# DLRM tower: division of the matmul-based embedding lookups between the Vector and Scalar engines, and the form of the Vector engine's one-hot instruction

A Trainium2 kernel in raw Bass, reviewed for correctness before it was run.

## The reference

~~~python
import numpy as np
import jax
import jax.numpy as jnp
def _softmax(x, axis=-1):
    return jax.nn.softmax(x, axis=axis)
def _gelu(x):
    return jax.nn.gelu(x, approximate=True)
def _silu(x):
    return jax.nn.silu(x)
def _sigmoid(x):
    return jax.nn.sigmoid(x)
def _layernorm(x, axis=-1, eps=1e-05):
    m = jnp.mean(x, axis=axis, keepdims=True)
    v = jnp.var(x, axis=axis, keepdims=True)
    return (x - m) / jnp.sqrt(v + eps)
def _scatter_add(tgt, idx, src, axis=0):
    return tgt.at[idx].add(src)
def _segment_sum(src, seg, n):
    return jax.ops.segment_sum(src, seg, n)
kernel_name = 'mk_dlrm_tower_d1_rec_r8_3a2b06'
def setup_inputs(seed: int=0):
    np.random.seed(seed)
    _w = jnp.asarray
    def _rec_inputs():
        import jax
        import jax.numpy as jnp
        _tk = jax.random.key(seed)
        ids = jnp.stack([jax.random.randint(jax.random.fold_in(_tk, 200 + f), (512,), 0, v, jnp.int32) for f, v in enumerate([1000, 12500, 1250, 1000, 12500, 1250, 1000, 125000, 12500, 1250, 1250, 1250, 1250, 12500, 1250, 1250, 12500, 12500, 1000, 1250, 12500, 1000, 1250, 12500, 1000, 1250])], axis=1)
        tbl_0 = 0.05 * jax.random.normal(jax.random.fold_in(_tk, 500 + 0), (1000, 128), jnp.float32)
        tbl_1 = 0.05 * jax.random.normal(jax.random.fold_in(_tk, 500 + 1), (12500, 128), jnp.float32)
        tbl_2 = 0.05 * jax.random.normal(jax.random.fold_in(_tk, 500 + 2), (1250, 128), jnp.float32)
        tbl_3 = 0.05 * jax.random.normal(jax.random.fold_in(_tk, 500 + 3), (1000, 128), jnp.float32)
        tbl_4 = 0.05 * jax.random.normal(jax.random.fold_in(_tk, 500 + 4), (12500, 128), jnp.float32)
        tbl_5 = 0.05 * jax.random.normal(jax.random.fold_in(_tk, 500 + 5), (1250, 128), jnp.float32)
        tbl_6 = 0.05 * jax.random.normal(jax.random.fold_in(_tk, 500 + 6), (1000, 128), jnp.float32)
        tbl_7 = 0.05 * jax.random.normal(jax.random.fold_in(_tk, 500 + 7), (125000, 128), jnp.float32)
        tbl_8 = 0.05 * jax.random.normal(jax.random.fold_in(_tk, 500 + 8), (12500, 128), jnp.float32)
        tbl_9 = 0.05 * jax.random.normal(jax.random.fold_in(_tk, 500 + 9), (1250, 128), jnp.float32)
        tbl_10 = 0.05 * jax.random.normal(jax.random.fold_in(_tk, 500 + 10), (1250, 128), jnp.float32)
        tbl_11 = 0.05 * jax.random.normal(jax.random.fold_in(_tk, 500 + 11), (1250, 128), jnp.float32)
        tbl_12 = 0.05 * jax.random.normal(jax.random.fold_in(_tk, 500 + 12), (1250, 128), jnp.float32)
        tbl_13 = 0.05 * jax.random.normal(jax.random.fold_in(_tk, 500 + 13), (12500, 128), jnp.float32)
        tbl_14 = 0.05 * jax.random.normal(jax.random.fold_in(_tk, 500 + 14), (1250, 128), jnp.float32)
        tbl_15 = 0.05 * jax.random.normal(jax.random.fold_in(_tk, 500 + 15), (1250, 128), jnp.float32)
        tbl_16 = 0.05 * jax.random.normal(jax.random.fold_in(_tk, 500 + 16), (12500, 128), jnp.float32)
        tbl_17 = 0.05 * jax.random.normal(jax.random.fold_in(_tk, 500 + 17), (12500, 128), jnp.float32)
        tbl_18 = 0.05 * jax.random.normal(jax.random.fold_in(_tk, 500 + 18), (1000, 128), jnp.float32)
        tbl_19 = 0.05 * jax.random.normal(jax.random.fold_in(_tk, 500 + 19), (1250, 128), jnp.float32)
        tbl_20 = 0.05 * jax.random.normal(jax.random.fold_in(_tk, 500 + 20), (12500, 128), jnp.float32)
        tbl_21 = 0.05 * jax.random.normal(jax.random.fold_in(_tk, 500 + 21), (1000, 128), jnp.float32)
        tbl_22 = 0.05 * jax.random.normal(jax.random.fold_in(_tk, 500 + 22), (1250, 128), jnp.float32)
        tbl_23 = 0.05 * jax.random.normal(jax.random.fold_in(_tk, 500 + 23), (12500, 128), jnp.float32)
        tbl_24 = 0.05 * jax.random.normal(jax.random.fold_in(_tk, 500 + 24), (1000, 128), jnp.float32)
        tbl_25 = 0.05 * jax.random.normal(jax.random.fold_in(_tk, 500 + 25), (1250, 128), jnp.float32)
        _rk = jax.random.fold_in(_tk, 7)
        r_dense_features = -0.000520686 + 1.00062 * jax.random.normal(jax.random.fold_in(_rk, 101), (512, 128), jnp.float32)
        W_top1 = 0.0405887 * jax.random.normal(jax.random.fold_in(_tk, 801), (607, 512), jnp.float32)
        W_top2 = 0.0441942 * jax.random.normal(jax.random.fold_in(_tk, 802), (512, 256), jnp.float32)
        W_top3 = 0.0625 * jax.random.normal(jax.random.fold_in(_tk, 803), (256, 1), jnp.float32)
        b_top1 = jnp.zeros((512,), jnp.float32)
        b_top2 = jnp.zeros((256,), jnp.float32)
        return (r_dense_features, ids, tbl_0, tbl_1, tbl_2, tbl_3, tbl_4, tbl_5, tbl_6, tbl_7, tbl_8, tbl_9, tbl_10, tbl_11, tbl_12, tbl_13, tbl_14, tbl_15, tbl_16, tbl_17, tbl_18, tbl_19, tbl_20, tbl_21, tbl_22, tbl_23, tbl_24, tbl_25, W_top1, b_top1, W_top2, b_top2, W_top3)
    r_dense_features, ids, tbl_0, tbl_1, tbl_2, tbl_3, tbl_4, tbl_5, tbl_6, tbl_7, tbl_8, tbl_9, tbl_10, tbl_11, tbl_12, tbl_13, tbl_14, tbl_15, tbl_16, tbl_17, tbl_18, tbl_19, tbl_20, tbl_21, tbl_22, tbl_23, tbl_24, tbl_25, W_top1, b_top1, W_top2, b_top2, W_top3 = _rec_inputs()
    def _L0_rec_setup():
        import jax, jax.numpy as jnp
        import numpy as np
        F = 26
        N = F + 1
        _TRIU_I, _TRIU_J = np.triu_indices(N, k=1)
        key = jax.random.key(seed)
        k1, k2 = jax.random.split(key)
        B, D = (2048, 128)
        dense_features = jax.random.normal(k1, (B, D), dtype=jnp.float32)
        sparse_features = jax.random.normal(k2, (B, F, D), dtype=jnp.float32)
        return {'dense_features': dense_features, 'sparse_features': sparse_features}
    _L0_rec_all = _L0_rec_setup()
    _L0_rec_in = {k: v for k, v in _L0_rec_all.items() if k in ()}
    del _L0_rec_all
    return {'r_dense_features': r_dense_features, 'ids': ids, 'tbl_0': tbl_0, 'tbl_1': tbl_1, 'tbl_2': tbl_2, 'tbl_3': tbl_3, 'tbl_4': tbl_4, 'tbl_5': tbl_5, 'tbl_6': tbl_6, 'tbl_7': tbl_7, 'tbl_8': tbl_8, 'tbl_9': tbl_9, 'tbl_10': tbl_10, 'tbl_11': tbl_11, 'tbl_12': tbl_12, 'tbl_13': tbl_13, 'tbl_14': tbl_14, 'tbl_15': tbl_15, 'tbl_16': tbl_16, 'tbl_17': tbl_17, 'tbl_18': tbl_18, 'tbl_19': tbl_19, 'tbl_20': tbl_20, 'tbl_21': tbl_21, 'tbl_22': tbl_22, 'tbl_23': tbl_23, 'tbl_24': tbl_24, 'tbl_25': tbl_25, 'W_top1': W_top1, 'b_top1': b_top1, 'W_top2': W_top2, 'b_top2': b_top2, 'W_top3': W_top3}
def reference(r_dense_features, ids, tbl_0, tbl_1, tbl_2, tbl_3, tbl_4, tbl_5, tbl_6, tbl_7, tbl_8, tbl_9, tbl_10, tbl_11, tbl_12, tbl_13, tbl_14, tbl_15, tbl_16, tbl_17, tbl_18, tbl_19, tbl_20, tbl_21, tbl_22, tbl_23, tbl_24, tbl_25, W_top1, b_top1, W_top2, b_top2, W_top3):
    import jax
    import jax.numpy as jnp
    def _L0_rec_ref(dense_features, sparse_features):
        import jax, jax.numpy as jnp
        import numpy as np
        F = 26
        N = F + 1
        _TRIU_I, _TRIU_J = np.triu_indices(N, k=1)
        combined = jnp.concatenate([dense_features[:, None, :], sparse_features], axis=1)
        interactions = jnp.einsum('bnd,bmd->bnm', combined, combined)
        interactions_flat = interactions[:, _TRIU_I, _TRIU_J]
        return jnp.concatenate([dense_features, interactions_flat], axis=1)
    e = jnp.stack([tbl_0[ids[:, 0]], tbl_1[ids[:, 1]], tbl_2[ids[:, 2]], tbl_3[ids[:, 3]], tbl_4[ids[:, 4]], tbl_5[ids[:, 5]], tbl_6[ids[:, 6]], tbl_7[ids[:, 7]], tbl_8[ids[:, 8]], tbl_9[ids[:, 9]], tbl_10[ids[:, 10]], tbl_11[ids[:, 11]], tbl_12[ids[:, 12]], tbl_13[ids[:, 13]], tbl_14[ids[:, 14]], tbl_15[ids[:, 15]], tbl_16[ids[:, 16]], tbl_17[ids[:, 17]], tbl_18[ids[:, 18]], tbl_19[ids[:, 19]], tbl_20[ids[:, 20]], tbl_21[ids[:, 21]], tbl_22[ids[:, 22]], tbl_23[ids[:, 23]], tbl_24[ids[:, 24]], tbl_25[ids[:, 25]]], axis=1)
    z = _L0_rec_ref(r_dense_features, e)
    z = z.reshape(z.shape[0], -1)
    h = jnp.concatenate([z, r_dense_features], axis=1)
    h = jnp.maximum(h @ W_top1 + b_top1, 0.0)
    h = jnp.maximum(h @ W_top2 + b_top2, 0.0)
    y = h @ W_top3
    return y
_drawn_inputs = setup_inputs
def setup_inputs(seed=0):
    import zlib
    import numpy as np
    out = dict(_drawn_inputs(seed))
    spreads = {'b_top1': (0.0, 0.1), 'b_top2': (0.0, 0.1)}
    factors = {}
    for name, (base, spread) in spreads.items():
        noise = np.random.default_rng([zlib.crc32(name.encode()), seed]).standard_normal(out[name].shape)
        drawn = base * np.exp(spread * noise) if base else spread * noise
        out[name] = jnp.asarray(drawn.astype(out[name].dtype))
    for name, factor in factors.items():
        out[name] = (out[name] * factor).astype(out[name].dtype)
    return out
~~~

## The kernel before

This version passed the check below.

~~~python
import numpy as np
import concourse.bass as bass
from concourse import mybir
from contextlib import ExitStack
FP32 = mybir.dt.float32
FP32R = mybir.dt.float32r
BF16 = mybir.dt.bfloat16
INT32 = mybir.dt.int32
UINT32 = mybir.dt.uint32
ACT = mybir.ActivationFunctionType
ALU = mybir.AluOpType
P = 128
B = 512
D = 128
TABLE_ROWS = [1000, 12500, 1250, 1000, 12500, 1250, 1000, 125000, 12500, 1250, 1250, 1250, 1250,
              12500, 1250, 1250, 12500, 12500, 1000, 1250, 12500, 1000, 1250, 12500, 1000, 1250]
TABLES = len(TABLE_ROWS)
N = TABLES + 1
NPAD = 32
H1, H2 = 512, 256
F1, F2 = H1 // P, H2 // P
PAIRS = N * (N - 1) // 2
TILES = B // P
QUADS = P // NPAD
LOOKUP_FROM = [0, 0, 0, 0, 0, 0, 1, 1, 2]
LOOKUPS = len(LOOKUP_FROM)
EARLY_LOOKUPS = LOOKUP_FROM.count(0)
BY_SIZE = sorted(range(TABLES), key=lambda f: TABLE_ROWS[f])
LOOKED_UP = BY_SIZE[:LOOKUPS]
GATHERED = sorted(BY_SIZE[LOOKUPS:])
SLOT_FEATURES = [f + 1 for f in LOOKED_UP] + [0] + [f + 1 for f in GATHERED]
DENSE_SLOT = LOOKUPS
FILL = 4
HALF = (N - 1) // 2
VECS = HALF + 1
VEC_SLOTS = -(-VECS // QUADS)
def gathered_slots(tile):
    return range(sum(first <= tile for first in LOOKUP_FROM), N)
def turn_fills(tile):
    slots = gathered_slots(tile)
    n = -(-len(slots) // FILL)
    return [range(max(slots.start, N - FILL * (n - k)), N - FILL * (n - k - 1)) for k in range(n)]
GATHERS = [(tile, slot) for tile in range(TILES) for slot in gathered_slots(tile) if slot != DENSE_SLOT]
GROUPS = P // QUADS
BANK = 512
GRAM_BANKS = 2
TURN_BANKS = 3
ROUND_GROUPS = 16
ROUNDS = GROUPS // ROUND_GROUPS
CHUNKS = [-(-TABLE_ROWS[f] // P) for f in LOOKED_UP]
CHUNKS_MAX = max(CHUNKS)
CHUNK_BASE = [sum(CHUNKS[:u]) for u in range(LOOKUPS + 1)]
TABLE_BUFS = 3
ONEHOT_MAX = max(n * (B - first * P) for n, first in zip(CHUNKS, LOOKUP_FROM))
WARM_UPS = 18
KEEP_WARM = 4
ACT_ROWS = 2 * NPAD
ACT_CHUNKS = 1
def dve_chunks(u):
    n = CHUNKS[u] - ACT_CHUNKS
    return [range(0, n // 2), range(n // 2, n)]
def chunk_rows(u, c):
    full = CHUNKS[u] - 1
    return P if c < full else TABLE_ROWS[LOOKED_UP[u]] - full * P
def chunk_row_ids():
    p = np.arange(P)
    columns = [p * (CHUNKS[u] - 1) + c if c < CHUNKS[u] - 1 else p + P * c
               for u in range(LOOKUPS) for c in range(CHUNKS[u])]
    return np.stack(columns, axis=1).astype(np.float32)
def pair_row(a, b):
    a, b = min(a, b), max(a, b)
    return D + a * N - a * (a + 1) // 2 + (b - a - 1)
def interaction_rows():
    rows = np.full((P, VEC_SLOTS), D + PAIRS + D)
    for t in range(VECS):
        for m in range(N):
            n = t if t < HALF and t < m <= t + HALF else t + HALF
            if m != n and m != t and (t < HALF or m < HALF):
                rows[(t % QUADS) * NPAD + m, t // QUADS] = pair_row(SLOT_FEATURES[n], SLOT_FEATURES[m])
    return rows
def schedule():
    steps = []
    def prepare(u):
        if u < LOOKUPS:
            steps.append(("prepare", u))
    def lookup(u):
        if u < LOOKUPS:
            steps.append(("lookup", u))
    def turns(tile, first, last):
        steps.extend(("turn", tile, k) for k in range(len(turn_fills(tile)))[first:last])
    def warm():
        steps.append(("warm", sum(kind == "gram" for kind, *_ in steps)))
    early = EARLY_LOOKUPS
    prepare(0)
    prepare(1)
    for k in range(max(early, len(turn_fills(0)))):
        if k < early:
            lookup(k)
            if k + 2 < early:
                prepare(k + 2)
        turns(0, k, k + 1)
        if k == early - 2:
            prepare(early)
    warm()
    steps.append(("gram", 0, 0))
    turns(1, 0, 1)
    steps.append(("gram", 0, 1))
    turns(1, 1, 2)
    prepare(early + 1)
    lookup(early)
    steps.append(("place", 0))
    turns(1, 2, 4)
    lookup(early + 1)
    turns(1, 4, None)
    prepare(early + 2)
    for tile in range(1, TILES - 1):
        warm()
        steps.append(("gram", tile, 0))
        turns(tile + 1, 0, 1)
        steps += [("layer1", tile - 1), ("relu1", tile - 1)]
        turns(tile + 1, 1, 2)
        steps += [("gram", tile, 1), ("layer2", tile - 1)]
        if tile == 1:
            lookup(early + 2)
        turns(tile + 1, 2, 3)
        steps.append(("place", tile))
        steps.append(("relu2", tile - 1))
        if tile == TILES - 2:
            steps += [("layer1", tile), ("relu1", tile)]
        turns(tile + 1, 3, None)
        steps += [("layer3", tile - 1), ("copy_y", tile - 1)]
    tile = TILES - 1
    warm()
    steps += [("gram", tile, 0), ("gram", tile, 1), ("layer2", tile - 1), ("place", tile),
              ("relu2", tile - 1), ("layer1", tile), ("relu1", tile), ("layer3", tile - 1), ("copy_y", tile - 1),
              ("layer2", tile), ("relu2", tile), ("layer3", tile), ("copy_y", tile)]
    return steps
def dlrm_tower(nc, dense, ids, lookup_ids, row_ids, tables, w1_pairs, w1_dense, w2, w3, b1, b2,
               ident, low_mask, out):
    ctx = ExitStack()
    with ctx:
        def sb(name, shape, dt=FP32):
            return ctx.enter_context(nc.sbuf_tensor(name, shape, dt))
        def pb(name, shape):
            return ctx.enter_context(nc.psum_tensor(name, shape, FP32))
        def sem(name):
            return ctx.enter_context(nc.semaphore(name))
        ids_sb = sb("ids_sb", [P, TILES, TABLES], INT32)
        dense_sb = sb("dense_sb", [P, TILES, D])
        rows_sb = sb("rows_sb", [P, len(GATHERS), D])
        table_sb = sb("table_sb", [P, TABLE_BUFS, CHUNKS_MAX, D])
        lookup_ids_sb = sb("lookup_ids_sb", [P, TABLE_BUFS, B], INT32)
        high_sb = sb("high_sb", [P, 2, CHUNKS_MAX, D], FP32R)
        low_sb = sb("low_sb", [P, 2, CHUNKS_MAX, D], FP32R)
        row_ids_sb = sb("row_ids_sb", [P, CHUNK_BASE[LOOKUPS]])
        onehot_sb = sb("onehot_sb", [P, 2, ONEHOT_MAX], FP32R)
        zeros_sb = sb("zeros_sb", [P, BANK], BF16)
        ident_sb = sb("ident_sb", [P, P])
        mask_sb = sb("mask_sb", [P, HALF], INT32)
        w1p_sb = sb("w1p_sb", [P, VEC_SLOTS, H1])
        w1d_sb = sb("w1d_sb", [P, 2, H1])
        w2_sb = sb("w2_sb", [P, F1, H2])
        w3_sb = sb("w3_sb", [P, F2])
        b1_sb = sb("b1_sb", [P, F1])
        b2_sb = sb("b2_sb", [P, F2])
        feats = sb("feats", [P, B, NPAD])
        vecs = sb("vecs", [P, 2, VECS, GROUPS])
        pairs = sb("pairs", [P, VEC_SLOTS, 2, P])
        h1_sb = sb("h1_sb", [P, F1, P])
        h2_sb = sb("h2_sb", [P, F2, P])
        y_sb = table_sb[0:1, 0, 0:B // D, :].rearrange("p c d -> p (c d)")
        turn_ps = [pb(f"turn_ps{i}", [P, FILL, P]) for i in range(TURN_BANKS)]
        gram_ps = [pb(f"gram_ps{i}", [P, BANK]) for i in range(GRAM_BANKS)]
        h1_ps = pb("h1_ps", [P, F1, P])
        place_ps = pb("place_ps", [P, VEC_SLOTS, P])
        tail_ps = pb("tail_ps", [P, BANK])
        h2_ps = tail_ps[:, 0:H2].rearrange("p (f b) -> p f b", f=F2)
        y_ps = tail_ps[0:1, H2:H2 + P]
        def h1_bank(tile, f):
            return turn_ps[0][:, 0, :] if (tile, f) == (TILES - 1, F1 - 1) else h1_ps[:, f, :]
        def h2_bank(tile, c):
            return turn_ps[1][:, 0, :] if (tile, c) == (TILES - 1, F2 - 1) else h2_ps[:, c, :]
        ids_loaded = sem("ids_loaded")
        ident_loaded = sem("ident_loaded")
        dense_loaded = sem("dense_loaded")
        mask_loaded = sem("mask_loaded")
        row_ids_loaded = sem("row_ids_loaded")
        lookup_ids_loaded = [sem(f"lookup_ids_loaded{u}") for u in range(LOOKUPS)]
        table_loaded = [[sem(f"table_loaded{u}_{part}") for part in range(2)] for u in range(LOOKUPS)]
        w1p_loaded = sem("w1p_loaded")
        w1d_loaded = sem("w1d_loaded")
        w2_loaded = sem("w2_loaded")
        small_loaded = sem("small_loaded")
        rows_gathered = [[sem(f"rows_gathered{t}_{k}") for k in range(len(turn_fills(t)))]
                         for t in range(TILES)]
        high_split = sem("high_split")
        low_split = sem("low_split")
        distance_made = sem("distance_made")
        onehot_dve = sem("onehot_dve")
        onehot_act = sem("onehot_act")
        chunk_used = sem("chunk_used")
        slots_zeroed = sem("slots_zeroed")
        zeros_made = sem("zeros_made")
        w1d_summed = sem("w1d_summed")
        turned = sem("turned")
        copied_act = sem("copied_act")
        copied_dve = sem("copied_dve")
        gram_done = sem("gram_done")
        high_taken = sem("high_taken")
        low_taken = sem("low_taken")
        place_done = sem("place_done")
        placed_act = sem("placed_act")
        placed_dve = sem("placed_dve")
        h1_done = sem("h1_done")
        h1_relu = sem("h1_relu")
        h2_done = sem("h2_done")
        h2_relu = sem("h2_relu")
        y_done = sem("y_done")
        y_copied = sem("y_copied")
        y_stored = sem("y_stored")
        def onehots(u, chunks):
            rows = B - LOOKUP_FROM[u] * P
            at = onehot_sb[:, u % 2, chunks[0] * rows:(chunks[-1] + 1) * rows]
            return at.rearrange("p (c b) -> p c b", b=rows)
        steps = schedule()
        fills = [step for step in steps if step[0] in ("lookup", "turn")]
        def copier(step):
            if step[0] == "lookup" or step[1] == 0:
                return "act"
            return "act" if step[2] % 2 else "dve"
        copied = {"act": copied_act, "dve": copied_dve}
        def copies(i, engine):
            return sum(copier(step) == engine for step in fills[:i])
        def wait_copied(engine, i):
            for name, copied_by in copied.items():
                if copies(i, name):
                    engine.wait_ge(copied_by, copies(i, name))
        def run(own):
            for kind, *args in steps:
                if kind in own:
                    own[kind](*args)
        def wait_filled(engine, i):
            if fills[i][0] == "lookup":
                engine.wait_ge(chunk_used, CHUNK_BASE[fills[i][1] + 1])
            else:
                engine.wait_ge(turned, sum(kind == "turn" for kind, *_ in fills[:i + 1]))
        block = ctx.enter_context(nc.Block())
        @block.sync
        def _(sp):
            def load_lookup(u):
                at, table, full = u % TABLE_BUFS, tables[LOOKED_UP[u]], CHUNKS[u] - 1
                if u >= TABLE_BUFS:
                    sp.wait_ge(onehot_act, ACT_CHUNKS * (u - TABLE_BUFS + 1))
                    sp.wait_ge(onehot_dve, 2 * (u - TABLE_BUFS + 1))
                    sp.wait_ge(low_split, 2 * (u - TABLE_BUFS + 1))
                sp.dma_start(lookup_ids_sb[:, at, :], lookup_ids[u:u + 1, :].to_broadcast([P, B])).then_inc(
                    lookup_ids_loaded[u], 16)
                by_chunk = table[0:full * P, :].rearrange("(p c) d -> p c d", c=full)
                for part, c in enumerate(dve_chunks(u)):
                    sp.dma_start(table_sb[:, at, c.start:c.stop, :],
                                 by_chunk[:, c.start:c.stop, :]).then_inc(table_loaded[u][part], 16)
                sp.dma_start(table_sb[0:chunk_rows(u, full), at, full, :],
                             table[full * P:, :]).then_inc(table_loaded[u][1], 16)
            sp.dma_start(ids_sb[:, :, :], ids).then_inc(ids_loaded, 16)
            sp.dma_start(row_ids_sb[:, :], row_ids).then_inc(row_ids_loaded, 16)
            load_lookup(0)
            sp.dma_start(ident_sb[:, :], ident).then_inc(ident_loaded, 16)
            sp.dma_start(dense_sb[:, :, :], dense).then_inc(dense_loaded, 16)
            for u in range(1, TABLE_BUFS):
                load_lookup(u)
            sp.dma_start(mask_sb[:, :], low_mask).then_inc(mask_loaded, 16)
            sp.dma_start(w1d_sb[:, :, :], w1_dense).then_inc(w1d_loaded, 16)
            sp.dma_start(b1_sb[:, :], b1).then_inc(small_loaded, 16)
            sp.dma_start(b2_sb[:, :], b2).then_inc(small_loaded, 16)
            sp.dma_start(w3_sb[:, :], w3).then_inc(small_loaded, 16)
            for u in range(TABLE_BUFS, LOOKUPS):
                load_lookup(u)
            sp.dma_start(w1p_sb[:, :, :], w1_pairs).then_inc(w1p_loaded, 16)
            sp.dma_start(w2_sb[:, :, :], w2).then_inc(w2_loaded, 16)
            sp.wait_ge(y_copied, TILES)
            sp.dma_start(out, y_sb[:, :]).then_inc(y_stored, 16)
            sp.wait_ge(y_stored, 16)
        @block.gpsimd
        def _(pool):
            pool.wait_ge(ids_loaded, 16)
            for tile in range(TILES):
                for k, slots in enumerate(turn_fills(tile)):
                    for slot in slots:
                        if slot != DENSE_SLOT:
                            f = SLOT_FEATURES[slot] - 1
                            pool.indirect_dma_start(
                                out=rows_sb[:, GATHERS.index((tile, slot)), :], out_offset=None, in_=tables[f],
                                in_offset=bass.IndirectOffsetOnAxis(
                                    ids_sb[:, tile, f:f + 1].bitcast(UINT32), 0),
                            ).then_inc(rows_gathered[tile][k], 16)
        @block.tensor
        def _(pe):
            def next_bank(step):
                i = fills.index(step)
                if i >= TURN_BANKS:
                    engine = copier(fills[i - TURN_BANKS])
                    pe.wait_ge(copied[engine], copies(i - TURN_BANKS + 1, engine))
                return turn_ps[i % TURN_BANKS]
            def turn(tile, k):
                bank, slots = next_bank(("turn", tile, k)), turn_fills(tile)[k]
                if tile == 0 and k == 0:
                    pe.wait_ge(ident_loaded, 16)
                    pe.wait_ge(dense_loaded, 16)
                if gathers := sum(slot != DENSE_SLOT for slot in slots):
                    pe.wait_ge(rows_gathered[tile][k], 16 * gathers)
                for n, slot in enumerate(slots):
                    rows = dense_sb[:, tile, :] if slot == DENSE_SLOT else rows_sb[:, GATHERS.index((tile, slot)), :]
                    last = nc.tensor.transpose(bank[:, n, :], rows, ident_sb[:, :])
                last.then_inc(turned, 1)
            def lookup(u):
                cols = slice(LOOKUP_FROM[u] * P, B)
                bank = next_bank(("lookup", u))[:, :, :].rearrange("p n b -> p (n b)")[:, cols]
                for c in range(CHUNKS[u]):
                    for part, chunks in enumerate(dve_chunks(u)):
                        if c == chunks[0]:
                            pe.wait_ge(high_split, 2 * u + part + 1)
                            pe.wait_ge(low_split, 2 * u + part + 1)
                            pe.wait_ge(onehot_dve, 2 * u + part + 1)
                    if c >= CHUNKS[u] - ACT_CHUNKS:
                        pe.wait_ge(onehot_act, ACT_CHUNKS * (u + 1) - (CHUNKS[u] - 1 - c))
                    rows = chunk_rows(u, c)
                    picked = onehots(u, [c])[0:rows, 0, :]
                    nc.tensor.matmul(bank, high_sb[0:rows, u % 2, c, :], picked, start=c == 0, stop=False)
                    nc.tensor.matmul(bank, low_sb[0:rows, u % 2, c, :], picked,
                                     start=False, stop=c == CHUNKS[u] - 1).then_inc(chunk_used, 1)
            def gram_round(tile, r):
                i = tile * ROUNDS + r
                if i == 0:
                    pe.wait_ge(slots_zeroed, 1)
                if r == 0:
                    needed = [("lookup", u) for u in range(LOOKUPS) if LOOKUP_FROM[u] <= tile]
                    needed += [("turn", tile, k) for k in range(len(turn_fills(tile)))]
                    wait_copied(pe, 1 + max(fills.index(step) for step in needed))
                if i >= GRAM_BANKS:
                    pe.wait_ge(low_taken, i - GRAM_BANKS + 1)
                for n in range(ROUND_GROUPS):
                    for q in range(QUADS):
                        b = tile * P + q * GROUPS + r * ROUND_GROUPS + n
                        last = nc.tensor.matmul(
                            gram_ps[i % GRAM_BANKS][q * NPAD:(q + 1) * NPAD, n * N:(n + 1) * N],
                            feats[:, b, :], feats[:, b, 0:N], start=True, stop=True)
                last.then_inc(gram_done, 1)
            def place(tile):
                pe.wait_ge(low_taken, (tile + 1) * ROUNDS)
                if tile > 0:
                    pe.wait_ge(placed_dve, tile)
                    pe.wait_ge(placed_act, tile)
                for q in range(QUADS):
                    for to in range(QUADS):
                        slots = len(range(to, VECS, QUADS))
                        last = nc.tensor.matmul(
                            place_ps[to * NPAD:(to + 1) * NPAD, 0:slots, q * GROUPS:(q + 1) * GROUPS],
                            ident_sb[:, q * NPAD:(q + 1) * NPAD], vecs[:, tile % 2, to:VECS:QUADS, :],
                            start=True, stop=True, tile_position=(0, to * NPAD))
                last.then_inc(place_done, 1)
            def layer1(tile):
                cols = slice(tile * P, (tile + 1) * P)
                if tile == 0:
                    pe.wait_ge(w1p_loaded, 16)
                    pe.wait_ge(w1d_summed, 1)
                else:
                    pe.wait_ge(h1_relu, F1 * tile)
                pe.wait_ge(placed_dve, tile + 1)
                pe.wait_ge(placed_act, tile + 1)
                for f in range(F1):
                    fs = slice(f * P, (f + 1) * P)
                    nc.tensor.matmul(h1_bank(tile, f), w1d_sb[:, 0, fs], feats[:, cols, DENSE_SLOT],
                                     start=True, stop=False)
                    for s in range(VEC_SLOTS):
                        k = min(QUADS, VECS - s * QUADS) * NPAD
                        last = nc.tensor.matmul(h1_bank(tile, f), w1p_sb[0:k, s, fs], pairs[0:k, s, tile % 2, :],
                                                start=False, stop=s == VEC_SLOTS - 1)
                    if f >= F1 - 2:
                        last.then_inc(h1_done, 1)
            def layer2(tile):
                if tile == 0:
                    pe.wait_ge(w2_loaded, 16)
                else:
                    pe.wait_ge(h2_relu, F2 * tile)
                    pe.wait_ge(y_copied, tile)
                for c in range(F2):
                    for f in range(F1):
                        if c == 0:
                            pe.wait_ge(h1_relu, F1 * tile + f + 1)
                        last = nc.tensor.matmul(h2_bank(tile, c), w2_sb[:, f, c * P:(c + 1) * P], h1_sb[:, f, :],
                                                start=f == 0, stop=f == F1 - 1)
                    last.then_inc(h2_done, 1)
            def layer3(tile):
                if tile == 0:
                    pe.wait_ge(small_loaded, 48)
                for c in range(F2):
                    pe.wait_ge(h2_relu, F2 * tile + (c + 1 if tile == TILES - 1 else F2))
                    last = nc.tensor.matmul(y_ps, w3_sb[:, c:c + 1], h2_sb[:, c, :],
                                            start=c == 0, stop=c == F2 - 1)
                last.then_inc(y_done, 1)
            def warm(rounds):
                if rounds >= GRAM_BANKS:
                    pe.wait_ge(low_taken, rounds - GRAM_BANKS + 1)
                for _ in range(KEEP_WARM):
                    nc.tensor.matmul(gram_ps[rounds % GRAM_BANKS][:, :], zeros_sb[:, 0:P], zeros_sb[:, :],
                                     start=True, stop=True)
            pe.wait_ge(zeros_made, 1)
            for _ in range(WARM_UPS):
                nc.tensor.matmul(gram_ps[0][:, :], zeros_sb[:, 0:P], zeros_sb[:, :], start=True, stop=True)
            run({"lookup": lookup, "turn": turn, "gram": gram_round, "warm": warm, "place": place,
                 "layer1": layer1, "layer2": layer2, "layer3": layer3})
        def copy_fill(copy, i):
            kind, which, *k = fills[i]
            if kind == "lookup":
                cols = slice(LOOKUP_FROM[which] * P, B)
                return copy(feats[:, cols, which], turn_ps[i % TURN_BANKS][:, :, :].rearrange("p n b -> p (n b)")[:, cols])
            slots = turn_fills(which)[k[0]]
            return copy(feats[:, which * P:(which + 1) * P, slots.start:slots.stop].rearrange("p b n -> p n b"),
                        turn_ps[i % TURN_BANKS][:, 0:len(slots), :])
        def gram_columns(tile, r, first, count):
            at = gram_ps[(tile * ROUNDS + r) % GRAM_BANKS][:, 0:ROUND_GROUPS * N].rearrange("p (g c) -> p g c", c=N)
            return at[:, :, first:first + count]
        def vec_places(tile, r, last):
            return vecs[:, tile % 2, 0:last, r * ROUND_GROUPS:(r + 1) * ROUND_GROUPS].rearrange("p t g -> p g t")
        def place_out(engine, copy, placed, tile, rows, slots):
            engine.wait_ge(place_done, tile + 1)
            if tile >= 2:
                engine.wait_ge(h1_done, 2 * (tile - 1))
            copy(pairs[rows, 0:slots, tile % 2, :], place_ps[rows, 0:slots, :]).then_inc(placed, 1)
        @block.scalar
        def _(act):
            def copy_out(*step):
                if copier(step) == "act":
                    i = fills.index(step)
                    wait_filled(act, i)
                    copy_fill(nc.scalar.copy, i).then_inc(copied_act, 1)
            def prepare(u):
                at, full, rest = u % TABLE_BUFS, CHUNKS[u] - 1, chunk_rows(u, CHUNKS[u] - 1)
                cols = slice(LOOKUP_FROM[u] * P, B)
                if u >= 2:
                    act.wait_ge(chunk_used, CHUNK_BASE[u - 1])
                for part, c in enumerate(dve_chunks(u)):
                    act.wait_ge(table_loaded[u][part], 16 * (part + 1))
                    last = nc.scalar.copy(high_sb[:, u % 2, c.start:c.stop, :], table_sb[:, at, c.start:c.stop, :])
                    if part == 1:
                        last = nc.scalar.copy(high_sb[0:rest, u % 2, full, :], table_sb[0:rest, at, full, :])
                    last.then_inc(high_split, 1)
                if u == 0:
                    act.wait_ge(row_ids_loaded, 16)
                act.wait_ge(lookup_ids_loaded[u], 16)
                chunks = range(CHUNKS[u] - ACT_CHUNKS, CHUNKS[u])
                for c in chunks:
                    row = CHUNK_BASE[u] + c
                    nc.scalar.activation(onehots(u, [c])[:, 0, :], lookup_ids_sb[:, at, cols], ACT.Abs,
                                         bias=row_ids_sb[:, row:row + 1], scale=-1.0).then_inc(distance_made, 1)
                for s, c in enumerate(chunks):
                    act.wait_ge(distance_made, u * ACT_CHUNKS + s + 1)
                    picked = onehots(u, [c])[:, 0, :]
                    nc.scalar.activation(picked, picked.bitcast(FP32), ACT.Relu,
                                         bias=1.0, scale=-1.0).then_inc(onehot_act, 1)
            def take_high(tile, r):
                i = tile * ROUNDS + r
                act.wait_ge(gram_done, i + 1)
                if r == 0 and tile >= 2:
                    act.wait_ge(place_done, tile - 1)
                nc.scalar.copy(vec_places(tile, r, VECS), gram_columns(tile, r, HALF, VECS)).then_inc(high_taken, 1)
            def place_part(tile):
                place_out(act, nc.scalar.copy, placed_act, tile, slice(0, ACT_ROWS), VEC_SLOTS)
            def copy_y(tile):
                act.wait_ge(y_done, tile + 1)
                if tile == 0:
                    act.wait_ge(low_split, 2 * LOOKUPS)
                nc.scalar.copy(y_sb[:, tile * P:(tile + 1) * P], y_ps).then_inc(y_copied, 1)
            run({"prepare": prepare, "lookup": lambda u: copy_out("lookup", u),
                 "turn": lambda tile, k: copy_out("turn", tile, k), "gram": take_high,
                 "place": place_part, "copy_y": copy_y})
        @block.vector
        def _(dve):
            def copy_out(*step):
                if copier(step) == "dve":
                    i = fills.index(step)
                    wait_filled(dve, i)
                    copy_fill(nc.vector.tensor_copy, i).then_inc(copied_dve, 1)
            def prepare(u):
                at, full, rest = u % TABLE_BUFS, CHUNKS[u] - 1, chunk_rows(u, CHUNKS[u] - 1)
                cols = slice(LOOKUP_FROM[u] * P, B)
                if u >= 2:
                    dve.wait_ge(chunk_used, CHUNK_BASE[u - 1])
                dve.wait_ge(lookup_ids_loaded[u], 16)
                for part, chunks in enumerate(dve_chunks(u)):
                    for c in chunks:
                        row = CHUNK_BASE[u] + c
                        last = nc.vector.tensor_scalar(onehots(u, [c])[:, 0, :], lookup_ids_sb[:, at, cols],
                                                       row_ids_sb[:, row:row + 1], None, ALU.is_equal)
                    last.then_inc(onehot_dve, 1)
                    dve.wait_ge(high_split, 2 * u + part + 1)
                    first, end = chunks.start, chunks.stop
                    last = nc.vector.tensor_tensor(low_sb[:, u % 2, first:end, :], table_sb[:, at, first:end, :],
                                                   high_sb[:, u % 2, first:end, :].bitcast(FP32), ALU.subtract)
                    if part == 1:
                        last = nc.vector.tensor_tensor(low_sb[0:rest, u % 2, full, :], table_sb[0:rest, at, full, :],
                                                       high_sb[0:rest, u % 2, full, :].bitcast(FP32), ALU.subtract)
                    last.then_inc(low_split, 1)
            def take_low(tile, r):
                i = tile * ROUNDS + r
                if i == 0:
                    dve.wait_ge(w1d_loaded, 16)
                    nc.vector.tensor_tensor(w1d_sb[:, 0, :], w1d_sb[:, 0, :], w1d_sb[:, 1, :],
                                            ALU.add).then_inc(w1d_summed, 1)
                    dve.wait_ge(mask_loaded, 16)
                dve.wait_ge(high_taken, i + 1)
                where = mask_sb[:, :].unsqueeze(1).to_broadcast([P, ROUND_GROUPS, HALF])
                nc.vector.copy_predicated(vec_places(tile, r, HALF), where,
                                          gram_columns(tile, r, 0, HALF)).then_inc(low_taken, 1)
            def place_part(tile):
                place_out(dve, nc.vector.tensor_copy, placed_dve, tile, slice(ACT_ROWS, P), VEC_SLOTS - 1)
            def relu1(tile):
                if tile == 0:
                    dve.wait_ge(small_loaded, 48)
                else:
                    dve.wait_ge(h2_done, F2 * tile)
                for f in range(F1):
                    if f == 0:
                        dve.wait_ge(h1_done, 2 * tile + (1 if tile == TILES - 1 else 2))
                    elif f == F1 - 1:
                        dve.wait_ge(h1_done, 2 * tile + 2)
                    nc.vector.tensor_scalar(h1_sb[:, f, :], h1_bank(tile, f), b1_sb[:, f:f + 1], 0.0,
                                            ALU.add, ALU.max).then_inc(h1_relu, 1)
            def relu2(tile):
                if tile > 0:
                    dve.wait_ge(y_done, tile)
                for c in range(F2):
                    dve.wait_ge(h2_done, F2 * tile + (c + 1 if tile == TILES - 1 else F2))
                    nc.vector.tensor_scalar(h2_sb[:, c, :], h2_bank(tile, c), b2_sb[:, c:c + 1], 0.0,
                                            ALU.add, ALU.max).then_inc(h2_relu, 1)
            nc.vector.memset(zeros_sb[:, :], 0.0).then_inc(zeros_made, 1)
            nc.vector.memset(feats[:, :, N:NPAD], 0.0).then_inc(slots_zeroed, 1)
            dve.wait_ge(row_ids_loaded, 16)
            run({"prepare": prepare, "lookup": lambda u: copy_out("lookup", u),
                 "turn": lambda tile, k: copy_out("turn", tile, k), "gram": take_low, "place": place_part,
                 "relu1": relu1, "relu2": relu2})
def kernel(**inputs):
    import concourse.bacc as bacc
    from concourse.bass_utils import run_bass_kernel_spmd
    host = {name: np.asarray(a) for name, a in inputs.items()}
    w1 = host["W_top1"]
    w1_padded = np.concatenate([w1, np.zeros((1, H1), w1.dtype)])
    m = np.arange(P)[:, None] % NPAD
    t = np.arange(HALF)[None, :]
    split = lambda a, parts: np.ascontiguousarray(a.reshape(parts, P, -1).transpose(1, 0, 2))
    arrays = {
        "dense": split(host["r_dense_features"], TILES),
        "ids": split(host["ids"], TILES),
        "lookup_ids": np.ascontiguousarray(host["ids"][:, LOOKED_UP].T),
        "row_ids": chunk_row_ids(),
        "w1_pairs": w1_padded[interaction_rows()],
        "w1_dense": np.ascontiguousarray(np.stack([w1[:D], w1[D + PAIRS:]], axis=1)),
        "w2": split(host["W_top2"], F1),
        "w3": np.ascontiguousarray(host["W_top3"].reshape(F2, P).T),
        "b1": np.ascontiguousarray(host["b_top1"].reshape(F1, P).T),
        "b2": np.ascontiguousarray(host["b_top2"].reshape(F2, P).T),
        "ident": np.eye(P, dtype=np.float32),
        "low_mask": ((m > t) & (m <= t + HALF)).astype(np.int32),
    }
    for f in range(TABLES):
        arrays[f"tbl_{f}"] = np.ascontiguousarray(host[f"tbl_{f}"])
    nc = bacc.Bacc("TRN2", target_bir_lowering=False, num_devices=1)
    aps = {name: nc.dram_tensor(f"in_{name}", a.shape, mybir.dt.from_np(a.dtype), kind="ExternalInput").ap()
           for name, a in arrays.items()}
    out = nc.dram_tensor("y", (1, B), FP32, kind="ExternalOutput").ap()
    tables = [aps.pop(f"tbl_{f}") for f in range(TABLES)]
    dlrm_tower(nc, tables=tables, out=out, **aps)
    result = run_bass_kernel_spmd(nc, [{f"in_{name}": a for name, a in arrays.items()}], core_ids=[0])
    return result.results[0]["y"].reshape(B, 1)
~~~

## The change

The nine smallest tables are looked up by multiplying one-hot matrices with table chunks that are split into a high and a low fp32r part. This version gives the Scalar engine two one-hot chunks per lookup instead of one, which takes work off the Vector engine. The Vector engine's `tensor_scalar` compare now also writes an accumulator, `matches_sb`, whose value nobody needs. That form stays out of the two-port mode, so GpSimd can keep generating descriptors for the row gathers while the one-hots are built.

~~~diff
--- before.py
+++ after.py
@@ -54,9 +54,9 @@
 ONEHOT_MAX = max(n * (B - first * P) for n, first in zip(CHUNKS, LOOKUP_FROM))
 WARM_UPS = 18
 KEEP_WARM = 4
 ACT_ROWS = 2 * NPAD
-ACT_CHUNKS = 1
+ACT_CHUNKS = 2
 def dve_chunks(u):
     n = CHUNKS[u] - ACT_CHUNKS
     return [range(0, n // 2), range(n // 2, n)]
 def chunk_rows(u, c):
@@ -152,8 +152,9 @@
         lookup_ids_sb = sb("lookup_ids_sb", [P, TABLE_BUFS, B], INT32)
         high_sb = sb("high_sb", [P, 2, CHUNKS_MAX, D], FP32R)
         low_sb = sb("low_sb", [P, 2, CHUNKS_MAX, D], FP32R)
         row_ids_sb = sb("row_ids_sb", [P, CHUNK_BASE[LOOKUPS]])
+        matches_sb = sb("matches_sb", [P, 1])
         onehot_sb = sb("onehot_sb", [P, 2, ONEHOT_MAX], FP32R)
         zeros_sb = sb("zeros_sb", [P, BANK], BF16)
         ident_sb = sb("ident_sb", [P, P])
         mask_sb = sb("mask_sb", [P, HALF], INT32)
@@ -490,9 +491,10 @@
                 for part, chunks in enumerate(dve_chunks(u)):
                     for c in chunks:
                         row = CHUNK_BASE[u] + c
                         last = nc.vector.tensor_scalar(onehots(u, [c])[:, 0, :], lookup_ids_sb[:, at, cols],
-                                                       row_ids_sb[:, row:row + 1], None, ALU.is_equal)
+                                                       row_ids_sb[:, row:row + 1], None, ALU.is_equal, ALU.add,
+                                                       accum_out=matches_sb[:, :])
                     last.then_inc(onehot_dve, 1)
                     dve.wait_ge(high_split, 2 * u + part + 1)
                     first, end = chunks.start, chunks.stop
                     last = nc.vector.tensor_tensor(low_sb[:, u % 2, first:end, :], table_sb[:, at, first:end, :],
~~~

## The check

The check is the build for the chip, then a run in the instruction-level simulator with its race detector on. The run must end, and the outputs must be finite and agree with the reference within bounds. The ways it can end:

A. it passes
B. a data race: two accesses to the same memory (SBUF, PSUM or DRAM) that nothing orders, a PSUM bank conflict among them
C. a semaphore race: a wait that different increments can meet, or an increment or clear that is not ordered with a wait and can change what the wait sees
D. deadlock or hang: instructions wait on each other for ever, whether the build finds the cycle, the simulator stops, or the run times out
E. NaN or inf turns up in an output or on the way
F. wrong values: finite, but they differ from the reference by more than the check allows
G. a read of memory that was never written or still holds another tile's data, or an access out of bounds
H. the build refuses the kernel: no space, an operand or instruction that the hardware rules do not allow, or a check of the builder such as low-precision accumulation
I. the chip stops the program with an error

## The review, before the run

**Who fills each table chunk (least trusted place).** `ACT_CHUNKS` feeds `dve_chunks(u)`, which is `n = CHUNKS[u] - ACT_CHUNKS` cut into two ranges. That function does more than divide the one-hots. Three other users load or split the table by it:
- SP loads `table_sb[:, at, c.start:c.stop, :]` per range.
- ACT copies `high_sb` per range.
- DVE subtracts into `low_sb` per range.

Outside the ranges, each of the three handles only one more chunk, `full = CHUNKS[u] - 1`.

With `ACT_CHUNKS = 1`, the ranges cover 0..full-1 and the extra chunk completes the set. With 2, the numbers are:
- Lookups 0..5 have 1000 rows, so `CHUNKS` = 8, `full` = 7 and n = 6. The ranges are 0..2 and 3..5, plus chunk 7. Chunk 6 is never loaded and never split.
- Lookups 6..8 have 1250 rows, so `CHUNKS` = 10, `full` = 9 and n = 8. The ranges are 0..3 and 4..7, plus chunk 9. Chunk 8 is missing.

PE still runs `for c in range(CHUNKS[u])`. For u = 0, c = 6 it multiplies `high_sb[0:rows, u % 2, c, :]` and then the same chunk of `low_sb`, with rows = 128. Nothing has written those bytes. Its waits are satisfied: `high_split` and `low_split` reach 2, and `onehot_act` reaches 1. So this is not a hang.

The simulator holds NaN there, and NaN times a one-hot zero is NaN. All 512 columns of the lookup-0 bank become NaN. They go through `copy_fill` into `feats`, then into the Gram matmuls and the output. Buffer 1 has the same hole at u = 1. No later write closes either hole before its first read.

**One-hots of the two ACT chunks.** `chunk_row_ids` supplies p*7+6 for chunk 6 and p+896 for chunk 7. `distance_made` is waited at `u * ACT_CHUNKS + s + 1`, matching two increments per lookup. PE waits for 2u+1 and then 2u+2 on `onehot_act`. Safe.

**Semaphore totals.** `onehot_dve`, `high_split` and `low_split` each get two per lookup, 18 in all. The y-copy wait of `2 * LOOKUPS` agrees. `chunk_used` still counts 6*8+3*10 = 78. `table_loaded[u][1]` still gets two DMAs against a wait of 32. Buffer reuse in SP waits for `ACT_CHUNKS * (u - TABLE_BUFS + 1)`, which scales. No hang.

**`matches_sb`.** Every DVE compare writes the same [P, 1] address, with no semaphore between consecutive compares. Nobody reads it. One engine's queue is FIFO, and the kernel already relies on DVE completing in order, because `last.then_inc(onehot_dve, 1)` covers a whole part. The Trainium skill's "VectorE: DVE Perf Modes" warns about same-engine read-after-write, and this is write-after-write. A strict race detector could still object, so some doubt remains. It would come before the first PE lookup.

**Form of the instruction.** `ALU.is_equal, ALU.add, accum_out=` has no second scalar, so add must serve as the reduction. The accumulator is fp32, and counts of at most 512 are exact. The Trainium skill's "SBUF — State Buffer" exempts the accumulating `tensor_scalar` from two-port mode, which supports the purpose. A builder refusal is possible but unlikely.

**Space.** Tensor bytes come to roughly 208,700 per partition, against about 212,992 usable. `matches_sb` adds 4 bytes before padding. PSUM is unchanged.

**One-hot buffer.** `ONEHOT_MAX` is 8*512 = 4096 elements, which covers 10*384. ACT and DVE write disjoint chunk ranges, and reuse waits on `chunk_used`. Safe.

**Downstream.** Gram, place, relu and MLP ordering are not touched.

**Which failure is seen.** The root cause is a read of never-written SBUF. Because such memory holds NaN, the visible failure is most likely a non-finite matmul result in the first lookup. A checker that names the uninitialised read itself would report G instead. Finite wrong values are improbable, because the buffers start as NaN.

A 2%, B 13%, C 1%, D 1%, E 46%, F 2%, G 31%, H 3%, I 1%.

Forecast: E

## The result

The version read memory that it had not written, or went out of bounds.

~~~text
RuntimeError: Attempt to read data for sbuf tensor high_sb (id: 11) accessed memory that's uninitialized
~~~

## The repair

A later version passed the same check. Against the failing version:

~~~diff
--- before.py
+++ after.py
@@ -56,9 +56,12 @@
 KEEP_WARM = 4
 ACT_ROWS = 2 * NPAD
 ACT_CHUNKS = 2
+def table_parts(u):
+    full = CHUNKS[u] - 1
+    return [range(0, full // 2), range(full // 2, full)]
 def dve_chunks(u):
-    n = CHUNKS[u] - ACT_CHUNKS
-    return [range(0, n // 2), range(n // 2, n)]
+    first, second = table_parts(u)
+    return [first, range(second.start, CHUNKS[u] - ACT_CHUNKS)]
 def chunk_rows(u, c):
     full = CHUNKS[u] - 1
     return P if c < full else TABLE_ROWS[LOOKED_UP[u]] - full * P
@@ -153,7 +156,7 @@
         high_sb = sb("high_sb", [P, 2, CHUNKS_MAX, D], FP32R)
         low_sb = sb("low_sb", [P, 2, CHUNKS_MAX, D], FP32R)
         row_ids_sb = sb("row_ids_sb", [P, CHUNK_BASE[LOOKUPS]])
-        matches_sb = sb("matches_sb", [P, 1])
+        matches_sb = sb("matches_sb", [P, CHUNK_BASE[LOOKUPS]])
         onehot_sb = sb("onehot_sb", [P, 2, ONEHOT_MAX], FP32R)
         zeros_sb = sb("zeros_sb", [P, BANK], BF16)
         ident_sb = sb("ident_sb", [P, P])
@@ -257,7 +260,7 @@
                 sp.dma_start(lookup_ids_sb[:, at, :], lookup_ids[u:u + 1, :].to_broadcast([P, B])).then_inc(
                     lookup_ids_loaded[u], 16)
                 by_chunk = table[0:full * P, :].rearrange("(p c) d -> p c d", c=full)
-                for part, c in enumerate(dve_chunks(u)):
+                for part, c in enumerate(table_parts(u)):
                     sp.dma_start(table_sb[:, at, c.start:c.stop, :],
                                  by_chunk[:, c.start:c.stop, :]).then_inc(table_loaded[u][part], 16)
                 sp.dma_start(table_sb[0:chunk_rows(u, full), at, full, :],
@@ -440,7 +443,7 @@
                 cols = slice(LOOKUP_FROM[u] * P, B)
                 if u >= 2:
                     act.wait_ge(chunk_used, CHUNK_BASE[u - 1])
-                for part, c in enumerate(dve_chunks(u)):
+                for part, c in enumerate(table_parts(u)):
                     act.wait_ge(table_loaded[u][part], 16 * (part + 1))
                     last = nc.scalar.copy(high_sb[:, u % 2, c.start:c.stop, :], table_sb[:, at, c.start:c.stop, :])
                     if part == 1:
@@ -493,10 +496,10 @@
                         row = CHUNK_BASE[u] + c
                         last = nc.vector.tensor_scalar(onehots(u, [c])[:, 0, :], lookup_ids_sb[:, at, cols],
                                                        row_ids_sb[:, row:row + 1], None, ALU.is_equal, ALU.add,
-                                                       accum_out=matches_sb[:, :])
+                                                       accum_out=matches_sb[:, row:row + 1])
                     last.then_inc(onehot_dve, 1)
                     dve.wait_ge(high_split, 2 * u + part + 1)
-                    first, end = chunks.start, chunks.stop
+                    first, end = table_parts(u)[part].start, table_parts(u)[part].stop
                     last = nc.vector.tensor_tensor(low_sb[:, u % 2, first:end, :], table_sb[:, at, first:end, :],
                                                    high_sb[:, u % 2, first:end, :].bitcast(FP32), ALU.subtract)
                     if part == 1:
~~~

## Which parts matter

Each of these was run through the same check:

- only the part of the repair at lines 59 to 61 (from `def dve_chunks(u):`) of the failing version: read memory that it had not written, or went out of bounds, as before
- only the part of the repair at lines 156 to 156 (from `matches_sb = sb("matches_sb", [P, 1])`) of the failing version: was refused by the build ("AssertionError: tensor_scalar accum_out must be a scalar (free_size=1), got 78 /   line 478, in dlrm_tower: @block.vector /   line 541, in _: run({"prepare": prepare, "lookup": lambda u: copy_out("lookup", u),")
- the repair without its part at lines 156 to 156 (from `matches_sb = sb("matches_sb", [P, 1])`) of the failing version: was refused by the build ("IndexError: slice (Some(1), Some(2), None) for dimension 1 is out of range [0, 1] for [128, 1] /   line 481, in dlrm_tower: @block.vector /   line 544, in _: run({"prepare": prepare, "lookup": lambda u: copy_out("lookup", u),")
- the repair without its part at lines 260 to 260 (from `for part, c in enumerate(dve_chunks(u)):`) of the failing version: read memory that it had not written, or went out of bounds ("RuntimeError: Attempt to read data for sbuf tensor table_sb (id: 9) accessed memory that's partially uninitialized")
- the repair without its part at lines 443 to 443 (from `for part, c in enumerate(dve_chunks(u)):`) of the failing version: read memory that it had not written, or went out of bounds ("RuntimeError: Attempt to read data for sbuf tensor high_sb (id: 11) accessed memory that's partially uninitialized")
- the repair without its part at lines 496 to 499 (from `accum_out=matches_sb[:, :])`) of the failing version: was refused by the build ("AssertionError: tensor_scalar accum_out must be a scalar (free_size=1), got 78 /   line 481, in dlrm_tower: @block.vector /   line 544, in _: run({"prepare": prepare, "lookup": lambda u: copy_out("lookup", u),")

## Why

**The fault.** `ACT_CHUNKS = 2` changes more than who builds the one-hots, because `dve_chunks(u)` has five kinds of user. SP loads `table_sb` by its ranges, ACT fills `high_sb` by them, DVE fills `low_sb` by them, DVE builds its one-hots by them, and PE places its waits by them. In the first three uses, the only chunk handled outside the ranges is `full = CHUNKS[u] - 1`. That covers everything when `ACT_CHUNKS` is 1 and leaves chunks out when it is larger.

**Arithmetic for u = 0.** The table has 1000 rows, so `CHUNKS[0]` is 8 and `full` is 7. With `n = CHUNKS[u] - ACT_CHUNKS` = 6, the ranges are chunks 0 to 2 and 3 to 5. Chunk 7 is handled separately, so nobody loads or splits chunk 6. The 1250-row lookups have 10 chunks and miss chunk 8 in the same way.

**How the message arises.** PE runs `for c in range(CHUNKS[u])` in `lookup(0)`. On the seventh trip, c = 6, its waits are met: `high_split` and `low_split` reach 2 from the two parts, and `onehot_act` reaches 1. The matmul then reads `high_sb[0:rows, u % 2, c, :]` with rows = 128, none of which was written. The tool names only the tensor. The code points to this matmul, because the other reader of `high_sb`, the DVE subtract, reads only chunks ACT has filled. The word "uninitialized", without "partially", fits a chunk that is wholly empty.

**What cures it.** The repair adds `table_parts(u)`, whose ranges always end at `full`. For u = 0 they are chunks 0 to 2 and 3 to 6. Three places switch to it:
- The SP load at line 260. Without it, the run stops on `table_sb` as "partially uninitialized": ACT copies chunks 3 to 6, and SP has loaded only 3 to 5.
- The ACT copy at line 443. Without it, `high_sb` is "partially uninitialized": the DVE subtract reads 3 to 6, and ACT has written only 3 to 5.
- The DVE line `first, end = table_parts(u)[part].start, table_parts(u)[part].stop`. No run isolates it, because its part also holds the `accum_out` change. By the code, leaving it out would leave chunk 6 of `low_sb` unwritten for the second matmul (not run).

This is a cure. The missing table rows are loaded, split and multiplied, and the outputs agree with the reference.

**What does not cure it.** The rewritten `dve_chunks` returns the same ranges as the failing one: 0 to 2 and 3 to 5 for 8 chunks, 0 to 3 and 4 to 7 for 10. Hence the part at lines 59 to 61 alone fails as before. That part is still needed, since it defines `table_parts`.

The widening of `matches_sb` has nothing to do with the unwritten read. The three build refusals show only that its declaration and the `accum_out` slice must change together. Whether the shared `[P, 1]` accumulator would have been reported once the read was cured is not settled. The table fix with both `matches_sb` lines left as they were was not run.

## On a chip

By the code, yes: chunk 6 of a 1000-row table holds 128 embedding rows, and PE would multiply whatever bytes lay in `high_sb` and `low_sb` in their place, so samples whose ids select those rows would get a wrong embedding. If the leftover bytes included NaN or inf, other samples could be spoiled too. No page states what unwritten SBUF holds on a chip, and no run on one is shown.

## The review in hindsight

The review found the cause exactly: "Chunk 6 is never loaded and never split", with the right counts for both table sizes and the right PE trip. It chose E instead of G.

The step that went wrong is "Because such memory holds NaN, the visible failure is most likely a non-finite matmul result in the first lookup." That assumed the checker lets the operand through and complains about the product. The review had already written "The root cause is a read of never-written SBUF", and the question was what fails first. The matmul takes `high_sb[0:rows, u % 2, c, :]` directly as an operand, so the unwritten read precedes any NaN result. The review mentioned this route ("A checker that names the uninitialised read itself would report G instead") and gave it 31%, but had no line of code to rank it second.

Clearing the semaphore totals was the useful step that ruled out a hang. The doubt about `matches_sb` remains open: the repair changes that buffer, but no run that got past the build changes it alone.

## What to carry to other kernels

When a constant that divides work changes, list every user of the helper derived from it, and check that loads, splits and consumers still cover the same index set. Here the helper served both as the one-hot division and as the table coverage, and the two agreed only at `ACT_CHUNKS = 1`. Semaphore counts per part do not reveal such a hole, because PE's waits before the read were met while one chunk was empty. Where a matmul, copy or subtract takes never-written SBUF as a direct operand, expect this check to name the read itself before any NaN result.
